# A change to a kernel

A Trainium2 kernel in raw Bass. Each change is traced through the code before it is run; then its result is given, and at the end why.

## The inputs

The reference program's inputs, by name, type and shape:

~~~text
x: float32 [64, 256, 512]
ctx_1024: float32 [64, 256, 512]
g_xattn: float32 [1]
g_ffn: float32 [1]
L0_xattn_ffn_w: float32 [512, 512]
L0_xattn_ffn_b: float32 [512]
L0_ffn_W_r: float32 [512, 512]
L0_ffn_W_k: float32 [512, 512]
L0_ffn_W_v: float32 [512, 512]
L0_ffn_mu_r: float32 [512]
L0_ffn_mu_k: float32 [512]
~~~

## The kernel

This version passes the check below. Parts that the changes do not touch are left out, as marked.

~~~python
from contextlib import ExitStack
import concourse.bass as bass
from concourse import mybir
F32 = mybir.dt.float32
F32R = mybir.dt.float32r
ALU = mybir.AluOpType
ACT = mybir.ActivationFunctionType
AX_X = mybir.AxisListType.X
P = 128
HEADS = 16
LN_EPS = 1e-5
def flamingo_block(nc, x, ctx_in, ctx_t, g_xattn, g_ffn, w_t, bias, mu, out):
    NB, T, D = x.shape
    HD = D // HEADS
    NU = T // P
    KC = D // P
    GR = P // HD
    CH = HEADS // GR
    SCALE = float(HD) ** -0.5
    assert NU == 2 and KC == 4 and GR == 4 and CH == 4 and HD == 32
    QK = 3 * HD
    ST = QK + 1
    es = ExitStack()
    with es:
        def sb(name, shape, dt=F32):
            return es.enter_context(nc.sbuf_tensor(name, shape, dt))
# ... lines 27 to 45 stand in the diff
        xn = sb("xn", [P, NU, D])
        xt = sb("xt", [P, KC, T + 1])
        xd = sb("xd", [P, KC, T])
        xm = sb("xm", [P, KC, T])
        xr_hi = sb("xr_hi", [P, KC, T], F32R)
        xr_lo = sb("xr_lo", [P, KC, T], F32R)
        xk_hi = sb("xk_hi", [P, KC, T], F32R)
        xk_lo = sb("xk_lo", [P, KC, T], F32R)
        ka_hi = sb("ka_hi", [P, KC, T], F32R)
        ka_lo = sb("ka_lo", [P, KC, T], F32R)
# ... lines 56 to 58 left out
        ident_r = sb("ident_r", [P, P], F32R)
# ... lines 60 to 78 left out
        bank = [es.enter_context(nc.psum_tensor(f"bank{n}", [P, 512], F32)) for n in range(8)]
        s_bank, st_bank, pv_bank, dense_bank, tp_bank = bank[0:2], bank[2:4], bank[4], bank[5:7], bank[7]
        x_loaded = sem("x_loaded")
        v_loaded = sem("v_loaded")
        k_loaded = sem("k_loaded")
# ... lines 84 to 96 left out
        rstd_ready = sem("rstd_ready")
        x_normed = sem("x_normed")
# ... lines 99 to 107 stand in the diff
        s_maxed = sem("s_maxed")
        m_turned = sem("m_turned")
        m_copied = sem("m_copied")
        st_ready = sem("st_ready")
# ... lines 112 to 118 stand in the diff
        o_hi_ready = sem("o_hi_ready")
        o_lo_ready = sem("o_lo_ready")
# ... lines 121 to 128 left out
        rstd2_ready = sem("rstd2_ready")
        xn_ready = sem("xn_ready")
        xn_turned = sem("xn_turned")
        xt_ready = sem("xt_ready")
        xd_ready = sem("xd_ready")
        xk_ready = sem("xk_ready")
        xk_hi_ready = sem("xk_hi_ready")
        xk_lo_ready = sem("xk_lo_ready")
        xr_ready = sem("xr_ready")
        xr_hi_ready = sem("xr_hi_ready")
        xr_lo_ready = sem("xr_lo_ready")
        kt_ready = sem("kt_ready")
        kt_relued = sem("kt_relued")
        ka_ready = sem("ka_ready")
        ka_hi_ready = sem("ka_hi_ready")
        ka_lo_ready = sem("ka_lo_ready")
# ... lines 145 to 149 left out
        def after(eng, s, value):
            if not isinstance(value, int) or value > 0:
                eng.wait_ge(s, value)
        def on(b):
            return not isinstance(b, int) or 0 <= b < NB
        def half_weight(w, n):
            return w[n // 2][:, 2 * (n % 2):2 * (n % 2) + 2, :].rearrange("p c n -> p (c n)")
# ... lines 157 to 163 stand in the diff
                iteration(pair * 2 - 7, 1)
            for i in range(NB - 2, NB + 3):
# ... lines 166 to 168 left out
        def _(sp):
            def load_w(i):
                if isinstance(i, int) and i == -1:
                    sp.wait_ge(setup_dve, 1)
                    sp.dma_start(b_rows[1:2, :].bitcast(F32), b_low.bitcast(F32)).then_inc(b_low_moved, 16)
                    sp.wait_ge(b_low_moved, 16)
                    sp.wait_ge(setup_act, 3)
                    for n in range(8):
                        sp.dma_start(w_raw[n].rearrange("p (c n) -> p c n", c=2),
                                     w_t[n // 2].rearrange("(h c p) n -> h p c n", h=2, p=P)[n % 2]
# ... lines 179 to 197 stand in the diff
                    sp.dma_start(q_st[QK:QK + 1, c, :, :].bitcast(F32),
                                 m_t[0:GR, :].bitcast(F32)).then_inc(m_moved[c % 2], 16)
# ... lines 200 to 209 stand in the diff
                                     ).then_inc(o_moved, 16)
            def store(b, par):
                if on(b):
# ... lines 213 to 236 stand in the diff
                sp.dma_start(gates[:, n:n + 1],
                             gate.rearrange("(a n) -> a n", a=1).broadcast_to([P, 1])).then_inc(setup_loaded, 16)
            sp.dma_start(b_raw, bias.rearrange("(a n) -> a n", a=1)).then_inc(setup_loaded, 16)
            pipeline(sp, iteration)
            sp.wait_ge(stored, 16 * NB)
        @block.gpsimd
        def _(pool):
# ... lines 244 to 248 left out
            def rstd_1(b):
                if on(b):
                    pool.wait_ge(var_ready, b + 1)
                    after(pool, x_normed, NU * b)
                    nc.gpsimd.tensor_tensor(rstd[:, 0, :], ve[:, 0, :], mhalf[:, 0:1].broadcast_to([P, NU]),
                                            ALU.pow).then_inc(rstd_ready, 1)
            def rstd_2(b, u):
                if on(b):
                    pool.wait_ge(var2_ready, NU * b + u + 1)
# ... lines 258 to 274 stand in the diff
                    after(pool, pv_ready, CH * b + c)
# ... lines 276 to 283 stand in the diff
                                            by_tile(o_hi, u).bitcast(F32), ALU.subtract).then_inc(o_lo_ready, 1)
            def x_diff(b, u):
                if on(b):
                    pool.wait_ge(xt_ready, NU * b + u + 1)
                    after(pool, xr_hi_ready, b)
                    after(pool, xr_lo_ready, b)
                    nc.gpsimd.tensor_tensor(xd[:, :, P * u:P * u + P], xt[:, :, 1 + P * u:1 + P * u + P],
                                            xt[:, :, P * u:P * u + P], ALU.subtract).then_inc(xd_ready, 1)
            def xk_low(b, half):
                if on(b):
                    pool.wait_ge(xk_ready, 2 * b + half + 1)
                    pool.wait_ge(xk_hi_ready, 2 * b + half + 1)
                    after(pool, kt_ready, 2 * b)
                    part = slice(2 * half, 2 * half + 2)
                    nc.gpsimd.tensor_tensor(xk_lo[:, part, :], xm[:, part, :], xk_hi[:, part, :].bitcast(F32),
                                            ALU.subtract).then_inc(xk_lo_ready, 1)
            def xr_low(b):
                if on(b):
                    pool.wait_ge(xr_ready, b + 1)
                    pool.wait_ge(xr_hi_ready, b + 1)
                    after(pool, r_ready, NU * b)
                    nc.gpsimd.tensor_tensor(xr_lo[:, :, :], xd[:, :, :], xr_hi[:, :, :].bitcast(F32),
                                            ALU.subtract).then_inc(xr_lo_ready, 1)
            def ka_square(b, half):
                if on(b):
                    pool.wait_ge(kt_relued, 2 * b + half + 1)
                    part = xm[:, 2 * half:2 * half + 2, :]
                    nc.gpsimd.tensor_tensor(part, part, part, ALU.mult).then_inc(ka_ready, 1)
            def ka_low(b, half):
                if on(b):
                    pool.wait_ge(ka_ready, 2 * b + half + 1)
                    pool.wait_ge(ka_hi_ready, 2 * b + half + 1)
                    after(pool, vv_ready, NU * b)
                    nc.gpsimd.tensor_tensor(ka_lo[:, 2 * half:2 * half + 2, :], xm[:, 2 * half:2 * half + 2, :],
                                            ka_hi[:, 2 * half:2 * half + 2, :].bitcast(F32),
# ... lines 319 to 335 stand in the diff
                rstd_2(i - 1, 1)
                x_diff(i - 1, 0)
# ... lines 338 to 352 stand in the diff
        def _(act):
            act.wait_ge(setup_pool, 2)
            nc.scalar.activation(ident_r[:, :], ident_raw, ACT.Copy).then_inc(setup_act, 1)
# ... lines 356 to 358 left out
            nc.scalar.activation(b_rows[0:1, :], b_raw, ACT.Copy).then_inc(setup_act, 1)
            def split_high(i, n):
                if isinstance(i, int) and i == 0:
                    act.wait_ge(w_loaded[n], 16)
                    nc.scalar.activation(half_weight(w_hi, n), w_raw[n], ACT.Copy).then_inc(w_hi_ready, 1)
# ... lines 364 to 366 left out
            def load_x1(b, par):
                if on(b):
                    after(act, stored, 16 * (b - 1))
                    act.dma_start(x1[:, par, :, :], x[b].rearrange("(u p) d -> p u d", p=P)).then_inc(x1_loaded, 16)
            def load_v(b):
                if on(b):
                    after(act, pv_ready, CH * b)
# ... lines 374 to 399 stand in the diff
                    if isinstance(b, int) and b == 0 and n == GR:
                        act.wait_ge(w_lo_ready, 2)
                    if n % GR == 0:
# ... lines 403 to 411 stand in the diff
            def z_relu(b, u):
                if on(b):
                    act.wait_ge(z_ready, NU * b + u + 1)
                    after(act, xn_turned, NU * (b - 1) + u + 1)
                    nc.scalar.activation(xn[:, u, :], dense_bank[u][:, :], ACT.Relu).then_inc(z_relued, 1)
            def xt_copy(b, u):
                if on(b):
                    act.wait_ge(xn_turned, NU * b + u + 1)
                    after(act, xr_ready, b)
                    nc.scalar.activation(xt[:, :, 1 + P * u:1 + P * u + P],
                                         tp_bank[:, :].rearrange("p (c t) -> p c t", c=KC),
                                         ACT.Copy).then_inc(xt_ready, 1)
            def xk_high(b, half):
                if on(b):
                    act.wait_ge(xk_ready, 2 * b + half + 1)
                    after(act, kt_ready, 2 * b)
                    part = slice(2 * half, 2 * half + 2)
# ... lines 429 to 440 left out
            def ka_high(b, half):
                if on(b):
                    act.wait_ge(ka_ready, 2 * b + half + 1)
                    after(act, vv_ready, NU * b)
                    nc.scalar.activation(ka_hi[:, 2 * half:2 * half + 2, :], xm[:, 2 * half:2 * half + 2, :],
                                         ACT.Copy).then_inc(ka_hi_ready, 1)
            def r_tanh(b, u):
                if on(b):
                    act.wait_ge(r_ready, NU * b + u + 1)
                    after(act, out_ready, NU * (b - 1) + u + 1)
                    nc.scalar.activation(th[:, u, :], dense_bank[u][:, :], ACT.Tanh,
# ... lines 452 to 511 stand in the diff
        def _(dve):
            nc.vector.memset(b_rows[:, :].bitcast(F32), 0.0)
# ... lines 514 to 516 left out
            nc.vector.memset(k_st[QK:P, :, :, :].bitcast(F32), 1.0).then_inc(setup_ones, 1)
            def split_low(i, n):
                if isinstance(i, int) and i == 0:
                    dve.wait_ge(w_hi_ready, n + 1)
                    nc.vector.tensor_tensor(half_weight(w_lo, n), w_raw[n], half_weight(w_hi, n).bitcast(F32),
                                            ALU.subtract).then_inc(w_lo_ready, 1)
            def stats_1(b):
                if on(b):
                    dve.wait_ge(x_loaded, 16 * GR * (b + 1))
                    for u in range(NU):
                        last = nc.vector.bn_stats(st6[:, 0, u, :], x_ln[:, u, :])
                    last.then_inc(stat1, 1)
                    dve.wait_ge(stat1, b + 1)
                    nc.vector.memset(carrier[:, :], 0.0)
                    for u in range(NU):
                        last = nc.vector.bn_aggr(mv[:, 0, u, :], st6[:, 0, u, :])
                    last.then_inc(mv1, 1)
                    dve.wait_ge(mv1, b + 1)
                    after(dve, rstd_ready, b)
                    nc.vector.tensor_scalar(ve[:, 0, :], mv[:, 0, :, 1], LN_EPS, None, ALU.add).then_inc(var_ready, 1)
            def norm_1(b):
                if on(b):
                    dve.wait_ge(rstd_ready, b + 1)
                    for u in range(NU):
                        nc.vector.tensor_scalar(x_ln[:, u, :], x_ln[:, u, :], mv[:, 0, u, 0:1], rstd[:, 0, u:u + 1],
                                                ALU.subtract, ALU.mult).then_inc(x_normed, 1)
# ... lines 543 to 552 stand in the diff
                    nc.vector.tensor_scalar(v_pos[:, :, :], v_pos[:, :, :], 0.0, None, ALU.max).then_inc(v_ready, 1)
            def head_max(b, n):
                if on(b):
                    dve.wait_ge(s_ready, HEADS * b + n + 1)
                    c = n // GR
                    if n % GR == 0:
                        after(dve, m_turned, CH * b + c - 1)
# ... lines 560 to 562 left out
            def copy_m(b, c):
                if on(b):
# ... lines 565 to 580 stand in the diff
                    dve.wait_ge(x1_loaded, 16 * (b + 1))
                    nc.vector.scalar_tensor_tensor(out=x1[:, par, u, :], in0=xn[:, u, :], scalar=tg[:, 0:1],
                                                   in1=x1[:, par, u, :], op0=ALU.mult, op1=ALU.add).then_inc(x1_ready, 1)
                    dve.wait_ge(x1_ready, NU * b + u + 1)
                    nc.vector.bn_stats(st6[:, 1, u, :], x1[:, par, u, :]).then_inc(stat2, 1)
# ... lines 586 to 589 left out
                    after(dve, rstd2_ready, NU * (b - 1) + u + 1)
# ... lines 591 to 597 left out
            def mix_k(b):
                if on(b):
                    dve.wait_ge(xd_ready, NU * (b + 1))
                    after(dve, ka_lo_ready, 2 * b)
                    for half in range(2):
                        for c in (2 * half, 2 * half + 1):
                            last = nc.vector.scalar_tensor_tensor(out=xm[:, c, :], in0=xd[:, c, :],
# ... lines 605 to 607 left out
            def mix_r(b):
                if on(b):
                    dve.wait_ge(xk_ready, 2 * (b + 1))
                    for c in range(KC):
                        last = nc.vector.scalar_tensor_tensor(out=xd[:, c, :], in0=xd[:, c, :], scalar=mu_sb[:, 0, c:c + 1],
                                                              in1=xt[:, c, 0:T], op0=ALU.mult, op1=ALU.add)
                    last.then_inc(xr_ready, 1)
            def finish(b, u, par):
                if on(b):
                    dve.wait_ge(vv_ready, NU * b + u + 1)
                    dve.wait_ge(th_ready, NU * b + u + 1)
                    nc.vector.scalar_tensor_tensor(out=th[:, u, :], in0=th[:, u, :], scalar=1.0,
                                                   in1=dense_bank[u][:, :], op0=ALU.add, op1=ALU.mult).then_inc(y_ready, 1)
                    dve.wait_ge(y_ready, NU * b + u + 1)
                    nc.vector.scalar_tensor_tensor(out=x1[:, par, u, :], in0=th[:, u, :], scalar=tgh[:, 0:1],
                                                   in1=x1[:, par, u, :], op0=ALU.mult, op1=ALU.add).then_inc(out_ready, 1)
            def iteration(i, par):
# ... lines 625 to 673 stand in the diff
            dve.wait_ge(setup_dve, 2)
            pipeline(dve, iteration)
        @block.tensor
        def _(pe):
# ... lines 678 to 685 left out
            def freed(*copies):
                for s, b, per, k in copies:
# ... lines 688 to 701 stand in the diff
                    pe.wait_ge(s_maxed, HEADS * b + GR * c + GR)
                    freed(*users)
                    for u in range(NU):
                        mm = nc.tensor.transpose(tp_bank[0:GR, P * u:P * u + P].bitcast(F32R),
                                                 m_nat[:, c % 2, u, :], ident_r[:, :])
                    mm.then_inc(m_turned, 1)
            def turn_xn(b, u, *users):
                if on(b):
                    pe.wait_ge(xn_ready, NU * b + u + 1)
                    freed(*users)
                    for c in range(KC):
                        mm = nc.tensor.transpose(tp_bank[:, P * c:P * c + P], xn[:, u, P * c:P * c + P],
                                                 ident_r[:, :].bitcast(F32))
                    mm.then_inc(xn_turned, 1)
            def scores(b, n):
# ... lines 717 to 725 stand in the diff
                                              k_st[0:QK, c, g, :], start=True, stop=True)
                    mm.then_inc(s_ready, 1)
            def shifted_scores(b, n):
                if on(b):
# ... lines 730 to 732 left out
                    after(pe, exp_ready, HEADS * b + n - 1)
                    for v in range(NU):
                        mm = nc.tensor.matmul(st_bank[n % 2][:, T * v:T * v + T], k_st[0:ST, c, g, P * v:P * v + P],
# ... lines 736 to 747 left out
            def denominators(b, c):
                if on(b):
# ... lines 750 to 755 left out
                    for n, per_head in enumerate(sums):
                        for g, moving in enumerate(per_head):
                            mm = nc.tensor.matmul(pv_bank[HD * g:HD * g + HD, T:2 * T], ones_r[:, 0:HD].bitcast(F32),
                                                  moving, start=(n == 0), stop=(n == len(sums) - 1))
                    mm.then_inc(pv_ready, 1)
            def product(dst, lhs, rhs, first, last):
                for n, (a, c) in enumerate(((0, 0), (1, 0), (0, 1))):
                    mm = nc.tensor.matmul(dst, lhs[a], rhs[c], start=first and n == 0, stop=last and n == 2)
                return mm
            def project(b, u, part, *users):
                if on(b):
# ... lines 767 to 771 left out
                    rows = slice(P * u, P * u + P)
                    mm = product(dense_bank[u][:, :], (o_hi[:, part, rows], o_lo[:, part, rows]),
# ... lines 774 to 776 left out
            def receptance(b, u, part, *users):
                if on(b):
# ... lines 779 to 782 left out
                    rows = slice(P * u, P * u + P)
                    mm = product(dense_bank[u][:, :], (xr_hi[:, part, rows], xr_lo[:, part, rows]),
# ... lines 785 to 787 left out
            def key(b, half, part, *users):
                if on(b):
# ... lines 790 to 797 left out
                    for kc in (2 * (part % 2), 2 * (part % 2) + 1):
                        mm = product(dense_bank[half][:, T * m:T * m + T],
# ... lines 800 to 803 left out
            def value(b, u, part, *users):
                if on(b):
# ... lines 806 to 810 left out
                    rows = slice(P * u, P * u + P)
                    mm = product(dense_bank[u][:, :], (ka_hi[:, part, rows], ka_lo[:, part, rows]),
                                 (w_hi[W_V][:, part, :], w_lo[W_V][:, part, :]), part == 0, part == KC - 1)
                    if part == KC - 1:
                        mm.then_inc(vv_ready, 1)
            def iteration(i, par):
                def dense(q, part):
                    b1, b2, u = i - 1, i - 2, q % 2
                    if q < 2:
                        key(b2, u, part, (y_ready, i - 3, NU, u + 1), (z_relued, b2, NU, u + 1))
                    elif q < 4:
                        project(b1, u, part, (kt_relued, b2, 2, u + 1))
                    elif q < 6:
# ... lines 824 to 850 stand in the diff
                scores(i, 7)
# ... lines 852 to 869 stand in the diff
                shifted_scores(i, 4)
                dense(2, 0)
                scores(i, 11)
                dense(2, 1)
                shifted_scores(i, 5)
                dense(2, 2)
# ... lines 876 to 916 stand in the diff
                dense(6, 1)
# ... lines 918 to 931 stand in the diff
                scores(i + 1, 6)
                dense(7, 3)
            pipeline(pe, iteration)
def kernel(**inputs):
# ... lines 936 to 941 left out
    ctx_t = ctx_in.reshape(nb, t, HEADS, d // HEADS).transpose(0, 3, 2, 1)
# ... lines 943 to 965 left out
~~~

## The check

Each version is built for the chip and then run in the instruction-level simulator with its race detector on. The run must end, and the outputs must be finite and agree with the reference within bounds. A version can fail by a data race, a semaphore race, a deadlock, NaN or inf, wrong values, a read of memory that it has not written, or a refusal by the build. The simulator fills memory that was never written with NaN and refuses most reads of bytes that still belong to an earlier tile. The race detector takes semaphore waits and drains, with what follows from them, as order. Queue order serves between TensorE's matmuls and transposes, except in the row-tile case below; on another engine it does not order a compute instruction's write after an earlier compute instruction's read, whatever the distance. It also counts as data races, when nothing orders them, two engines on one PSUM bank and 32-partition quadrant, reads included; two matmuls from different row tiles of one tiling mode into one bank and quadrant; and two Pool instructions in which different Q7 cores both read or both write the same 16 partitions, the cores being counted from each operand's start partition. A wait on an engine's compute instruction covers its earlier compute instructions. Most reads of SBUF or PSUM bytes last written under another tensor's name are refused, padding included.

## Change 1, to the kernel above

~~~diff
--- before.py
+++ after.py
@@ -27,19 +27,27 @@
         def sem(name):
             return es.enter_context(nc.semaphore(name))
         o_dram = nc.dram_tensor("o_dram", [CH, GR, HD, GR, T // GR], F32, kind="Internal").ap()
+        den_dram = nc.dram_tensor("den_dram", [2, GR, 2 * GR, T // GR], F32, kind="Internal").ap()
+        rden_dram = nc.dram_tensor("rden_dram", [2, GR, 2 * GR, T // GR], F32, kind="Internal").ap()
+        q_dram = nc.dram_tensor("q_dram", [2, 2, P, CH, T], F32, kind="Internal").ap()
+        k_dram = nc.dram_tensor("k_dram", [2, 2, P, CH, T], F32, kind="Internal").ap()
         w_hi = [sb(f"w_hi{n}", [P, KC, D], F32R) for n in range(4)]
         w_lo = [sb(f"w_lo{n}", [P, KC, D], F32R) for n in range(4)]
         W_X, W_R, W_K, W_V = range(4)
         x_ln = sb("x_ln", [P, NU, D])
-        q_nat = sb("q_nat", [P, NU, HEADS, 3, HD], F32R)
+        q_low_t = sb("q_low_t", [P, NU, CH, P])
         v_pos = sb("v_pos", [P, NU, D])
-        k_raw = sb("k_raw", [P, GR, T])
+        k_raw = sb("k_raw", [P, CH, T])
+        k_high_t = sb("k_high_t", [P, CH, T])
         k_st = sb("k_st", [P, CH, GR, T], F32R)
         q_st = sb("q_st", [P, CH, GR, T], F32R)
         probs = sb("probs", [P, 2, GR, NU, T])
         p_sum = sb("p_sum", [P, GR, T])
-        o_val = sb("o_val", [P, T])
+        o_val = sb("o_val", [P, 2 * T])
         o_mv = sb("o_mv", [P, 2 * GR, T // GR])
+        rd_mv = sb("rd_mv", [P, 2 * GR, T // GR])
+        den = sb("den", [P, 2 * T // P * GR])
+        rden = sb("rden", [P, 2 * T // P * GR])
         o_hi = sb("o_hi", [P, KC, T], F32R)
         o_lo = sb("o_lo", [P, KC, T], F32R)
         x1 = sb("x1", [P, 2, NU, D])
@@ -99,9 +107,10 @@
         q_hi_ready = sem("q_hi_ready")
         q_lo_ready = sem("q_lo_ready")
         q_turned = sem("q_turned")
-        q_stacked = sem("q_stacked")
+        q_written = sem("q_written")
+        k_written = sem("k_written")
+        stacked = [sem(f"stacked{c}") for c in range(CH)]
         v_ready = sem("v_ready")
-        k_pos = sem("k_pos")
         k_hi_ready = sem("k_hi_ready")
         k_lo_ready = sem("k_lo_ready")
         s_ready = sem("s_ready")
@@ -112,7 +121,11 @@
         exp_ready = sem("exp_ready")
         p_summed = sem("p_summed")
         pv_ready = sem("pv_ready")
+        den_moved = sem("den_moved")
         rden_ready = sem("rden_ready")
+        rden_written = sem("rden_written")
+        rd_moved = sem("rd_moved")
+        o_scaled = sem("o_scaled")
         o_ready = sem("o_ready")
         o_written = sem("o_written")
         o_moved = sem("o_moved")
@@ -157,7 +170,7 @@
         def by_tile(o, u):
             return o[:, :, P * u:P * u + P].rearrange("p k (g a) -> p k g a", g=2 * GR)
         def pipeline(eng, iteration):
-            for i in range(-1, 4):
+            for i in range(-2, 4):
                 iteration(i, i % 2)
             with eng.Fori(6, NB // 2 + 3) as pair:
                 iteration(pair * 2 - 8, 0)
@@ -179,19 +192,43 @@
                                      ).then_inc(w_loaded[n], 16)
             def load_x(b):
                 if on(b):
-                    after(sp, q_lo_ready, 2 * b)
-                    after(sp, q_hi_ready, 2 * b)
+                    after(sp, q_written, 64 * b)
                     for m in range(GR):
                         part = slice(P // 2 * (m % 2), P // 2 * (m % 2) + P // 2)
                         sp.dma_start(x_ln[part, m // 2, :],
                                      x[b].rearrange("(a k m) d -> m k a d", k=KC, m=GR)[m]).then_inc(x_loaded, 16)
-            def load_k(b, c):
-                if on(b):
-                    after(sp, k_hi_ready, CH * b + c)
-                    after(sp, k_lo_ready, CH * b + c)
+            def load_k(b):
+                if on(b):
+                    after(sp, k_written, 32 * b)
+                    for g in range(GR):
+                        sp.dma_start(k_raw[HD * g:HD * g + HD, :, :],
+                                     ctx_t[b].rearrange("f (c g) t -> g f c t", g=GR)[g]).then_inc(k_loaded, 16)
+            def write_qk(b, par):
+                if on(b):
+                    sp.wait_ge(q_hi_ready, NU * (b + 1))
+                    sp.wait_ge(q_lo_ready, NU * (b + 1))
+                    after(sp, s_ready, HEADS * (b - 1))
+                    for u in range(NU):
+                        for half, tile in enumerate((x_ln[:, u, :].rearrange("p (c t) -> p c t", c=CH),
+                                                     q_low_t[:, u, :, :])):
+                            sp.dma_start(q_dram[par, half][:, :, P * u:P * u + P], tile).then_inc(q_written, 16)
+                    sp.wait_ge(k_hi_ready, b + 1)
+                    sp.wait_ge(k_lo_ready, b + 1)
+                    for half, tile in enumerate((k_high_t, k_raw)):
+                        sp.dma_start(k_dram[par, half], tile[:, :, :]).then_inc(k_written, 16)
+            def stack(b, c, par):
+                if on(b):
+                    sp.wait_ge(q_written, 64 * (b + 1))
+                    sp.wait_ge(k_written, 32 * (b + 1))
+                    after(sp, st_ready, HEADS * (b - 1) + GR * c + GR)
                     for r in range(3):
-                        sp.dma_start(k_raw[HD * r:HD * r + HD, :, :],
-                                     ctx_t[b][:, GR * c:GR * c + GR, :]).then_inc(k_loaded, 16)
+                        rows = slice(HD * r, HD * r + HD)
+                        sp.dma_start(k_st[rows, c, :, :].bitcast(F32),
+                                     k_dram[par, r // 2].rearrange("(g f) c t -> c f g t", g=GR)[c]
+                                     ).then_inc(stacked[c], 16)
+                        sp.dma_start(q_st[rows, c, :, :].bitcast(F32),
+                                     q_dram[par, r % 2].rearrange("(g f) c t -> c f g t", g=GR)[c]
+                                     ).then_inc(stacked[c], 16)
             def move_m(b, c):
                 if on(b):
                     sp.wait_ge(m_copied, CH * b + c + 1)
@@ -200,10 +237,36 @@
             def write_o(b, c):
                 if on(b):
                     sp.wait_ge(o_ready, CH * b + c + 1)
-                    sp.dma_start(o_dram[c].rearrange("g f m r -> (g f) (m r)"), o_val[:, :]).then_inc(o_written, 16)
+                    sp.dma_start(o_dram[c].rearrange("g f m r -> (g f) (m r)"), o_val[:, 0:T]).then_inc(o_written, 16)
+                    if c % 2 == 0:
+                        after(sp, den_moved, 16 * (NU * (b - 1) + c // 2 + 1))
+                    sp.dma_start(den_dram[c // 2][:, GR * (c % 2):GR * (c % 2) + GR, :].rearrange("m g r -> g m r"),
+                                 o_val[0:P:HD, T:2 * T].rearrange("g (m r) -> g m r", m=GR)).then_inc(o_written, 16)
+            def read_den(b, u):
+                if on(b):
+                    sp.wait_ge(o_written, 32 * (CH * b + 2 * u + 2))
+                    after(sp, rden_ready, NU * b + u)
+                    sp.dma_start(den[:, :], den_dram[u].rearrange("m h (s w) -> (m h s) w", w=2 * T // P * GR)
+                                 ).then_inc(den_moved, 16)
+            def write_rden(b, u):
+                if on(b):
+                    sp.wait_ge(rden_ready, NU * b + u + 1)
+                    after(sp, rd_moved, 16 * GR * (NU * (b - 1) + u + 1))
+                    sp.dma_start(rden_dram[u].rearrange("m h (s w) -> (m h s) w", w=2 * T // P * GR),
+                                 rden[:, :]).then_inc(rden_written, 16)
+            def read_rd(b, u):
+                if on(b):
+                    sp.wait_ge(rden_written, 16 * (NU * b + u + 1))
+                    after(sp, o_scaled, NU * b + u)
+                    for m in range(GR):
+                        sp.dma_start(rd_mv[HD * m:HD * m + HD, :, :].rearrange("p h r -> p (h r)"),
+                                     rden_dram[u, m:m + 1].rearrange("m h r -> m (h r)").broadcast_to([HD, 2 * T])
+                                     ).then_inc(rd_moved, 16)
             def read_o(b, u):
                 if on(b):
-                    sp.wait_ge(o_written, 16 * (CH * b + 2 * u + 2))
+                    sp.wait_ge(o_written, 32 * (CH * b + 2 * u + 2))
+                    after(sp, o_hi_ready, NU * b + u)
+                    after(sp, o_lo_ready, NU * b + u)
                     for m in range(GR):
                         sp.dma_start(o_mv[HD * m:HD * m + HD, :, :],
                                      o_dram[2 * u:2 * u + 2, :, :, m, :].rearrange("c g f r -> f (c g) r")
@@ -213,24 +276,31 @@
                     sp.wait_ge(out_ready, NU * (b + 1))
                     sp.dma_start(out[b].rearrange("(u p) d -> p u d", p=P), x1[:, par, :, :]).then_inc(stored, 16)
             def iteration(i, par):
-                load_k(i, 3)
+                load_x(i + 2)
+                load_k(i + 2)
+                stack(i, 3, par)
                 store(i - 3, 1 - par)
                 move_m(i, 1)
                 write_o(i - 1, 3)
+                read_den(i - 1, 1)
                 read_o(i - 1, 1)
-                load_k(i + 1, 0)
+                stack(i + 1, 0, 1 - par)
+                write_rden(i - 1, 1)
+                read_rd(i - 1, 1)
                 move_m(i, 2)
                 write_o(i, 0)
-                load_k(i + 1, 1)
-                load_x(i + 2)
+                stack(i + 1, 1, 1 - par)
+                write_qk(i + 2, par)
                 move_m(i, 3)
                 write_o(i, 1)
-                load_k(i + 1, 2)
+                read_den(i, 0)
+                stack(i + 1, 2, 1 - par)
+                read_o(i, 0)
                 move_m(i + 1, 0)
                 load_w(i)
-                read_o(i, 0)
+                write_rden(i, 0)
+                read_rd(i, 0)
                 write_o(i, 2)
-            load_x(0)
             sp.dma_start(mu_sb[:, 0, :], mu[0]).then_inc(setup_loaded, 16)
             sp.dma_start(mu_sb[:, 1, :], mu[1]).then_inc(setup_loaded, 16)
             for n, gate in enumerate((g_xattn, g_ffn)):
@@ -258,17 +328,6 @@
                     after(pool, xn_ready, NU * (b - 1) + u + 1)
                     nc.gpsimd.tensor_tensor(rstd[:, 1, u:u + 1], ve[:, 1, u:u + 1], mhalf[:, 0:1],
                                             ALU.pow).then_inc(rstd2_ready, 1)
-            def k_low(b, c, *before):
-                if on(b):
-                    for batch, s, count in before:
-                        if on(batch):
-                            after(pool, s, count)
-                    pool.wait_ge(k_pos, CH * b + c + 1)
-                    pool.wait_ge(k_hi_ready, CH * b + c + 1)
-                    rows = slice(2 * HD, 3 * HD)
-                    nc.gpsimd.tensor_tensor(k_st[rows, c, :, :], k_raw[rows, :, :], k_st[rows, c, :, :].bitcast(F32),
-                                            ALU.subtract).then_inc(k_lo_ready, 1)
-                    pool.wait_ge(k_lo_ready, CH * b + c + 1)
             def p_add(b, c, half):
                 if on(b):
                     pool.wait_ge(exp_ready, HEADS * b + GR * c + 2 * half + 2)
@@ -276,8 +335,14 @@
                     two = slice(2 * half, 2 * half + 2)
                     nc.gpsimd.tensor_tensor(p_sum[:, two, :], probs[:, c % 2, two, 0, :], probs[:, c % 2, two, 1, :],
                                             ALU.add).then_inc(p_summed, 1)
+            def o_scale(b, u):
+                if on(b):
+                    pool.wait_ge(o_moved, 16 * GR * (NU * b + u + 1))
+                    pool.wait_ge(rd_moved, 16 * GR * (NU * b + u + 1))
+                    nc.gpsimd.tensor_tensor(o_mv[:, :, :], o_mv[:, :, :], rd_mv[:, :, :], ALU.mult).then_inc(o_scaled, 1)
             def o_low(b, u):
                 if on(b):
+                    pool.wait_ge(o_scaled, NU * b + u + 1)
                     pool.wait_ge(o_hi_ready, NU * b + u + 1)
                     after(pool, z_ready, NU * (b - 1) + u + 1)
                     nc.gpsimd.tensor_tensor(by_tile(o_lo, u), o_mv[:, :, :].rearrange("p g (k a) -> p k g a", k=KC),
@@ -319,17 +384,13 @@
                                             ALU.subtract).then_inc(ka_lo_ready, 1)
             def iteration(i, par):
                 rstd_1(i + 1)
-                k_low(i, 3,
-                      (i + 1, rstd_ready, i + 2), (i - 1, o_lo_ready, 2 * (i - 1) + 1))
                 ka_square(i - 2, 0)
                 p_add(i, 0, 0)
                 ka_square(i - 2, 1)
                 p_add(i, 0, 1)
+                xr_low(i - 2)
+                o_scale(i - 1, 1)
                 o_low(i - 1, 1)
-                xr_low(i - 2)
-                k_low(i + 1, 0,
-                      (i - 2, xr_lo_ready, i - 1), (i - 1, o_lo_ready, 2 * (i - 1) + 2),
-                      (i, p_summed, 6 * i + 2), (i - 2, ka_ready, 2 * (i - 2) + 2))
                 rstd_2(i - 1, 0)
                 p_add(i, 1, 0)
                 p_add(i, 1, 1)
@@ -338,15 +399,11 @@
                 ka_low(i - 2, 0)
                 ka_low(i - 2, 1)
                 x_diff(i - 1, 1)
-                k_low(i + 1, 1,
-                      (i - 1, xd_ready, 2 * (i - 1) + 2), (i - 2, ka_lo_ready, 2 * (i - 2) + 2),
-                      (i - 1, rstd2_ready, 2 * (i - 1) + 2), (i, p_summed, 6 * i + 4))
                 p_add(i, 2, 0)
                 p_add(i, 2, 1)
                 xk_low(i - 1, 0)
                 xk_low(i - 1, 1)
-                k_low(i + 1, 2,
-                      (i - 1, xk_lo_ready, 2 * (i - 1) + 2), (i, p_summed, 6 * i + 6))
+                o_scale(i, 0)
                 o_low(i, 0)
             pipeline(pool, iteration)
         @block.scalar
@@ -374,26 +431,13 @@
                     act.dma_start(v_pos[:, :, :], ctx_in[b].rearrange("(v p) d -> p v d", p=P)).then_inc(v_loaded, 16)
             def q_high(b, u):
                 if on(b):
-                    act.wait_ge(x_normed, NU * b + u + 1)
-                    after(act, q_turned, 2 * CH * b)
-                    xu = x_ln[:, u, :].rearrange("p (h f) -> p h f", h=HEADS)
-                    nc.scalar.activation(q_nat[:, u, :, 0, :], xu, ACT.Relu)
-                    nc.scalar.activation(q_nat[:, u, :, 2, :], xu, ACT.Relu).then_inc(q_hi_ready, 1)
-            def q_stack(b, c, u):
-                if on(b):
-                    act.wait_ge(q_turned, 2 * CH * b + 2 * c + u + 1)
-                    after(act, st_ready, HEADS * (b - 1) + GR * c + GR)
-                    nc.scalar.activation(q_st[0:QK, c, :, P * u:P * u + P],
-                                         tp_bank[0:QK, :].rearrange("p (g t) -> p g t", g=GR),
-                                         ACT.Copy).then_inc(q_stacked, 1)
-            def k_high(b, c):
-                if on(b):
-                    act.wait_ge(k_loaded, 48 * (CH * b + c + 1))
-                    after(act, st_ready, HEADS * (b - 1) + GR * c + GR)
-                    nc.scalar.activation(k_st[0:QK, c, :, :], k_raw[0:QK, :, :], ACT.Relu).then_inc(k_hi_ready, 1)
-                    rows = slice(2 * HD, 3 * HD)
-                    act.wait_ge(k_hi_ready, CH * b + c + 1)
-                    nc.scalar.activation(k_raw[rows, :, :], k_raw[rows, :, :], ACT.Relu).then_inc(k_pos, 1)
+                    act.wait_ge(q_turned, NU * b + u + 1)
+                    nc.scalar.activation(x_ln[:, u, :].bitcast(F32R), tp_bank[:, :], ACT.Relu).then_inc(q_hi_ready, 1)
+            def k_high(b):
+                if on(b):
+                    act.wait_ge(k_loaded, 16 * GR * (b + 1))
+                    after(act, k_written, 32 * b)
+                    nc.scalar.activation(k_high_t[:, :, :].bitcast(F32R), k_raw[:, :, :], ACT.Relu).then_inc(k_hi_ready, 1)
             def exponent(b, n):
                 if on(b):
                     act.wait_ge(st_ready, HEADS * b + n + 1)
@@ -403,9 +447,14 @@
                         after(act, pv_ready, CH * b + n // GR - 1)
                     nc.scalar.activation(probs[:, n // GR % 2, n % GR, :, :].rearrange("p v t -> p (v t)"),
                                          st_bank[n % 2][:, :], ACT.Exp, scale=SCALE).then_inc(exp_ready, 1)
+            def o_copy(b, c):
+                if on(b):
+                    act.wait_ge(pv_ready, CH * b + c + 1)
+                    after(act, o_written, 32 * (CH * b + c))
+                    nc.scalar.activation(o_val[:, :], pv_bank[:, :], ACT.Copy).then_inc(o_ready, 1)
             def o_high(b, u):
                 if on(b):
-                    act.wait_ge(o_moved, 16 * GR * (NU * b + u + 1))
+                    act.wait_ge(o_scaled, NU * b + u + 1)
                     after(act, z_ready, NU * (b - 1) + u + 1)
                     nc.scalar.activation(by_tile(o_hi, u), o_mv[:, :, :].rearrange("p g (k a) -> p k g a", k=KC),
                                          ACT.Copy).then_inc(o_hi_ready, 1)
@@ -452,60 +501,53 @@
                                          scale=0.5).then_inc(th_ready, 1)
             def iteration(i, par):
                 weights_split(i)
-                q_stack(i, 2, 1)
                 exponent(i, 0)
                 exponent(i, 1)
                 split_high(i, 0)
-                k_high(i, 3)
-                q_stack(i, 3, 0)
                 load_x1(i - 1, 1 - par)
                 exponent(i, 2)
                 split_high(i, 1)
+                o_copy(i - 1, 3)
                 kt_relu(i - 2, 0)
-                q_stack(i, 3, 1)
                 split_high(i, 2)
                 load_v(i)
-                q_high(i + 1, 0)
                 split_high(i, 3)
                 exponent(i, 3)
                 exponent(i, 4)
                 kt_relu(i - 2, 1)
-                q_high(i + 1, 1)
-                o_high(i - 1, 1)
                 exponent(i, 5)
                 split_high(i, 4)
                 xr_high(i - 2)
+                o_high(i - 1, 1)
                 exponent(i, 6)
                 split_high(i, 5)
                 z_relu(i - 1, 0)
-                q_stack(i + 1, 0, 0)
-                k_high(i + 1, 0)
+                q_high(i + 2, 0)
                 exponent(i, 7)
+                o_copy(i, 0)
                 split_high(i, 6)
-                q_stack(i + 1, 0, 1)
+                k_high(i + 2)
+                q_high(i + 2, 1)
                 exponent(i, 8)
                 split_high(i, 7)
                 ka_high(i - 2, 0)
                 z_relu(i - 1, 1)
-                q_stack(i + 1, 1, 0)
                 ka_high(i - 2, 1)
                 exponent(i, 9)
                 xt_copy(i - 1, 0)
                 exponent(i, 10)
                 r_tanh(i - 2, 0)
                 xt_copy(i - 1, 1)
-                k_high(i + 1, 1)
                 exponent(i, 11)
-                q_stack(i + 1, 1, 1)
+                o_copy(i, 1)
                 exponent(i, 12)
                 xk_high(i - 1, 0)
                 r_tanh(i - 2, 1)
                 exponent(i, 13)
                 xk_high(i - 1, 1)
-                k_high(i + 1, 2)
-                q_stack(i + 1, 2, 0)
                 exponent(i, 14)
                 exponent(i, 15)
+                o_copy(i, 2)
                 o_high(i, 0)
             pipeline(act, iteration)
         @block.vector
@@ -543,10 +585,16 @@
             def q_low(b, u):
                 if on(b):
                     dve.wait_ge(q_hi_ready, NU * b + u + 1)
-                    nc.vector.scalar_tensor_tensor(out=q_nat[:, u, :, 1, :],
-                                                   in0=x_ln[:, u, :].rearrange("p (h f) -> p h f", h=HEADS), scalar=0.0,
-                                                   in1=q_nat[:, u, :, 0, :].bitcast(F32), op0=ALU.max,
-                                                   op1=ALU.subtract).then_inc(q_lo_ready, 1)
+                    after(dve, q_written, 64 * b)
+                    nc.vector.scalar_tensor_tensor(out=q_low_t[:, u, :, :].rearrange("p c t -> p (c t)").bitcast(F32R),
+                                                   in0=tp_bank[:, :], scalar=0.0, in1=x_ln[:, u, :],
+                                                   op0=ALU.max, op1=ALU.subtract).then_inc(q_lo_ready, 1)
+            def k_low(b):
+                if on(b):
+                    dve.wait_ge(k_hi_ready, b + 1)
+                    nc.vector.scalar_tensor_tensor(out=k_raw[:, :, :].bitcast(F32R), in0=k_raw[:, :, :], scalar=0.0,
+                                                   in1=k_high_t[:, :, :], op0=ALU.max,
+                                                   op1=ALU.subtract).then_inc(k_lo_ready, 1)
             def relu_v(b):
                 if on(b):
                     dve.wait_ge(v_loaded, 16 * (b + 1))
@@ -565,16 +613,11 @@
                     dve.wait_ge(m_turned, CH * b + c + 1)
                     after(dve, m_moved[(c + 1) % 2], 16 * (2 * b + (c + 1) // 2))
                     nc.vector.tensor_copy(m_t[0:GR, :], tp_bank[0:GR, 0:T]).then_inc(m_copied, 1)
-            def norm_o(b, c):
-                if on(b):
-                    dve.wait_ge(pv_ready, CH * b + c + 1)
-                    after(dve, o_written, 16 * (CH * b + c))
-                    if c % 2 == 1:
-                        after(dve, o_lo_ready, NU * b + c // 2)
-                    nc.vector.reciprocal(o_val[:, :], pv_bank[:, T:2 * T]).then_inc(rden_ready, 1)
-                    dve.wait_ge(rden_ready, CH * b + c + 1)
-                    nc.vector.tensor_tensor(o_val[:, :], pv_bank[:, 0:T], o_val[:, :],
-                                            ALU.mult).then_inc(o_ready, 1)
+            def recip_o(b, u):
+                if on(b):
+                    dve.wait_ge(den_moved, 16 * (NU * b + u + 1))
+                    after(dve, rden_written, 16 * (NU * b + u))
+                    nc.vector.reciprocal(rden[:, :], den[:, :]).then_inc(rden_ready, 1)
             def add_x(b, u, par):
                 if on(b):
                     dve.wait_ge(z_relued, NU * b + u + 1)
@@ -625,49 +668,47 @@
                 head_max(i, 7)
                 finish(i - 3, 1, 1 - par)
                 copy_m(i, 1)
-                norm_o(i - 1, 3)
                 mix_r(i - 2)
                 split_low(i, 0)
                 head_max(i, 8)
-                norm_1(i + 1)
+                stats_1(i + 2)
                 split_low(i, 1)
                 head_max(i, 9)
+                relu_v(i)
                 head_max(i, 10)
+                recip_o(i - 1, 1)
+                norm_1(i + 2)
                 split_low(i, 2)
-                q_low(i + 1, 0)
                 head_max(i, 11)
-                relu_v(i)
                 split_low(i, 3)
                 head_max(i, 12)
                 split_low(i, 4)
                 copy_m(i, 2)
-                q_low(i + 1, 1)
-                norm_o(i, 0)
                 head_max(i, 13)
+                q_low(i + 2, 0)
                 head_max(i, 14)
                 add_x(i - 1, 0, 1 - par)
                 split_low(i, 5)
                 split_low(i, 6)
+                q_low(i + 2, 1)
                 head_max(i, 15)
                 norm_2(i - 1, 0, 1 - par)
                 add_x(i - 1, 1, 1 - par)
                 copy_m(i, 3)
                 norm_2(i - 1, 1, 1 - par)
+                k_low(i + 2)
                 head_max(i + 1, 0)
                 split_low(i, 7)
-                norm_o(i, 1)
                 head_max(i + 1, 1)
                 head_max(i + 1, 2)
                 mix_k(i - 1)
                 head_max(i + 1, 3)
                 copy_m(i + 1, 0)
                 head_max(i + 1, 4)
-                stats_1(i + 2)
+                recip_o(i, 0)
                 finish(i - 2, 0, par)
                 head_max(i + 1, 5)
-                norm_o(i, 2)
                 head_max(i + 1, 6)
-            stats_1(0)
             dve.wait_ge(setup_act, 3)
             nc.vector.tensor_tensor(b_low, b_raw, b_rows[0:1, :].bitcast(F32), ALU.subtract).then_inc(setup_dve, 1)
             nc.vector.tensor_scalar(tgh[:, :], tg[:, 1:2], 0.5, None, ALU.mult).then_inc(setup_dve, 1)
@@ -688,14 +729,13 @@
                     if on(b):
                         after(pe, s, b * per + k)
                         break
-            def turn_q(b, c, u, *users):
-                if on(b):
-                    pe.wait_ge(q_hi_ready, NU * b + u + 1)
-                    pe.wait_ge(q_lo_ready, NU * b + u + 1)
+            def turn_q(b, u, *users):
+                if on(b):
+                    pe.wait_ge(x_normed, NU * b + u + 1)
                     freed(*users)
-                    for g in range(GR):
-                        mm = nc.tensor.transpose(tp_bank[0:QK, P * g:P * g + P].bitcast(F32R),
-                                                 q_nat[:, u, GR * c + g, :, :], ident_r[:, :])
+                    for c in range(KC):
+                        mm = nc.tensor.transpose(tp_bank[:, P * c:P * c + P], x_ln[:, u, P * c:P * c + P],
+                                                 ident_r[:, :].bitcast(F32))
                     mm.then_inc(q_turned, 1)
             def turn_m(b, c, *users):
                 if on(b):
@@ -717,9 +757,7 @@
                 if on(b):
                     c, g = n // GR, n % GR
                     if g == 0:
-                        pe.wait_ge(q_stacked, 2 * CH * b + 2 * c + 2)
-                        pe.wait_ge(k_hi_ready, CH * b + c + 1)
-                        pe.wait_ge(k_lo_ready, CH * b + c + 1)
+                        pe.wait_ge(stacked[c], 16 * 6 * (b + 1))
                     after(pe, s_maxed, HEADS * b + n - 1)
                     for u in range(NU):
                         mm = nc.tensor.matmul(s_bank[n % 2][:, T * u:T * u + T], q_st[0:QK, c, g, P * u:P * u + P],
@@ -824,27 +862,24 @@
                         receptance(b2, u, part, (z_relued, b1, NU, u + 1), (kt_relued, b2, 2, u + 1))
                     else:
                         value(b2, u, part, (th_ready, b2, NU, u + 1))
-                turns = [("q", i, 2, 1), ("m", i, 1, 0), ("q", i, 3, 0), ("q", i, 3, 1),
-                         ("m", i, 2, 0), ("q", i + 1, 0, 0), ("q", i + 1, 0, 1), ("q", i + 1, 1, 0),
-                         ("x", i - 1, 0, 0), ("m", i, 3, 0), ("x", i - 1, 0, 1), ("q", i + 1, 1, 1),
-                         ("m", i + 1, 0, 0), ("q", i + 1, 2, 0)]
-                def copy_of(kind, b, c, u):
+                turns = [("m", i, 1), ("m", i, 2), ("q", i + 2, 0), ("q", i + 2, 1),
+                         ("x", i - 1, 0), ("m", i, 3), ("x", i - 1, 1), ("m", i + 1, 0)]
+                def copy_of(kind, b, n):
                     if kind == "q":
-                        return q_stacked, b, 2 * CH, 2 * c + u + 1
+                        return q_lo_ready, b, NU, n + 1
                     if kind == "m":
-                        return m_copied, b, CH, c + 1
-                    return xt_ready, b, NU, u + 1
+                        return m_copied, b, CH, n + 1
+                    return xt_ready, b, NU, n + 1
                 def turn(n):
-                    kind, b, c, u = turns[n]
+                    kind, b, part = turns[n]
                     users = [copy_of(*t) for t in reversed(turns[:n])]
-                    users += [copy_of(t[0], t[1] - 1, *t[2:]) for t in reversed(turns)]
+                    users += [copy_of(t[0], t[1] - 1, t[2]) for t in reversed(turns)]
                     if kind == "q":
-                        turn_q(b, c, u, *users)
+                        turn_q(b, part, *users)
                     elif kind == "m":
-                        turn_m(b, c, *users)
+                        turn_m(b, part, *users)
                     else:
-                        turn_xn(b, u, *users)
-                turn(0)
+                        turn_xn(b, part, *users)
                 shifted_scores(i, 0)
                 weights_split(i)
                 dense(0, 0)
@@ -852,18 +887,16 @@
                 dense(0, 1)
                 shifted_scores(i, 1)
                 values(i - 1, 3)
-                turn(1)
+                turn(0)
                 denominators(i - 1, 3)
                 dense(0, 2)
                 scores(i, 8)
                 dense(0, 3)
-                turn(2)
                 shifted_scores(i, 2)
                 scores(i, 9)
                 dense(1, 0)
                 dense(1, 1)
                 shifted_scores(i, 3)
-                turn(3)
                 dense(1, 2)
                 scores(i, 10)
                 dense(1, 3)
@@ -876,41 +909,39 @@
                 scores(i, 12)
                 dense(2, 3)
                 values(i, 0)
-                turn(4)
+                turn(1)
                 denominators(i, 0)
                 shifted_scores(i, 6)
-                turn(5)
                 dense(3, 0)
                 scores(i, 13)
+                turn(2)
                 shifted_scores(i, 7)
                 dense(3, 1)
                 dense(3, 2)
                 scores(i, 14)
-                turn(6)
+                turn(3)
                 dense(3, 3)
                 shifted_scores(i, 8)
                 dense(4, 0)
                 scores(i, 15)
-                turn(7)
                 dense(4, 1)
                 shifted_scores(i, 9)
                 dense(4, 2)
                 values(i, 1)
-                turn(8)
+                turn(4)
                 scores(i + 1, 0)
                 dense(4, 3)
-                turn(9)
+                turn(5)
                 shifted_scores(i, 10)
                 dense(5, 0)
                 denominators(i, 1)
-                turn(10)
+                turn(6)
                 scores(i + 1, 1)
                 dense(5, 1)
                 shifted_scores(i, 11)
                 dense(5, 2)
                 scores(i + 1, 2)
                 dense(5, 3)
-                turn(11)
                 shifted_scores(i, 12)
                 dense(6, 0)
                 scores(i + 1, 3)
@@ -918,14 +949,13 @@
                 shifted_scores(i, 13)
                 dense(6, 2)
                 values(i, 2)
-                turn(12)
+                turn(7)
                 scores(i + 1, 4)
                 dense(6, 3)
                 shifted_scores(i, 14)
                 dense(7, 0)
                 scores(i + 1, 5)
                 denominators(i, 2)
-                turn(13)
                 dense(7, 1)
                 shifted_scores(i, 15)
                 dense(7, 2)
~~~

### Trace

1. The diff, hunk by hunk.
 - Buffers: `q_nat` is removed. `q_low_t`, `k_high_t`, `rd_mv`, `den`, `rden` and four DRAM scratch tensors are added, and `o_val` doubles.
 - Semaphores: `q_stacked` and `k_pos` are removed. `q_written`, `k_written`, `stacked[c]`, `den_moved`, `rden_written`, `rd_moved` and `o_scaled` are added.
 - `pipeline` starts at -2.
 - SP: `load_k` takes a whole batch. `write_qk`, `stack`, `read_den`, `write_rden` and `read_rd` are new, and `load_x(i + 2)` moves to the head.
 - Pool: `k_low` is removed and `o_scale` added. The iteration still begins `rstd_1(i + 1)`.
 - ACT: `q_high` reads `tp_bank`, `k_high` is per batch, `o_copy` is new and the stack copies go.
 - DVE: `q_low`, `k_low` and `recip_o` are new or changed, `norm_o` is removed. `stats_1(i + 2)` moves early, `norm_1(i + 1)` becomes `norm_1(i + 2)`, and the prologue `stats_1(0)` goes.
 - PE: `turn_q` transposes `x_ln`, `scores` waits on `stacked[c]`, and `turns` has 8 entries.

2. Space. `q_nat` gives back 2·16·96·4 = 12288 bytes per partition. Added are 4096 (`q_low_t`), 4096 (`k_high_t`), 1024 (`o_val`), 2048 (`rd_mv`) and 64 + 64, which is 11392. `k_raw` keeps 4096. The total shrinks.

3. Layouts. Does the stacking keep high, low, high for q and high, high, low for k? `r % 2` gives 0, 1, 0 and `r // 2` gives 0, 0, 1, as the removed code had. Transposed chunk c has row 32g + f for head 4c + g. `"(g f) c t -> c f g t"` indexed by c gives [32, 4, 256], the shape of `q_st[rows, c, :, :]`. `load_k` puts f of head (c g) at row 32g + f, so the k side matches. `den_dram[u]` holds 4·8·64 = 2048 values, and `den` is [128, 16]. This closes.

4. Semaphore totals. `write_qk` issues 4 q DMAs (64) and 2 k DMAs (32) per batch, matching `64 * b` and `32 * b`. `stack` issues 6 DMAs on `stacked[c]`, matching `16 * 6 * (b + 1)`. The next `stack` on the same c waits for `st_ready` up to 16(b-1)+4c+4, which PE reaches after its own `stacked[c]` wait. Reuse of `q_dram[par]` after two batches waits `s_ready` at 16(b-1), the end of the scores of b-2. The Trainium skill says only the full DMA count means the data landed, and every wait here is for a full total.

5. `tp_bank`. `q_high` waits `q_turned`, `q_low` waits `q_hi_ready`, and the next transpose waits `q_lo_ready` through `freed`. At i = -1, `turn(2)` (q of batch 1, part 0) finds the previous trip's q entry, batch 0 part 1: `q_lo_ready` >= 2. `turn(7)` finds batch 1 part 1: value 4. For i = 0, `turn(0)` finds `m_copied` >= 1. No two engines meet in the bank.

6. `ident_r`. The old `turn_q` got order from ACT through `q_hi_ready`. Is it lost? The new one waits `x_normed`, incremented by DVE after `dve.wait_ge(setup_act, 3)`, and ACT's first setup increment is on the `ident_r` copy. It closes.

7. The layer-norm chain. DVE in trip i runs `stats_1(i + 2)`, which increments `var_ready` to i+3. It then reaches `norm_1(i + 2)`, which does `dve.wait_ge(rstd_ready, b + 1)`, so it needs i+3. Only `rstd_1` increments `rstd_ready`. Pool's trip i calls `rstd_1(i + 1)`, whose increment brings the count to i+2. All of Pool's iteration is printed and it has no other `rstd_1`. So the increment to i+3 comes at the head of Pool's trip i+1. Can Pool finish trip i while DVE stands at `norm_1(i + 2)`?

8. First trips.
 - i = -2: DVE does `stats_1(0)`, then `norm_1(0)` waits for 1. Every Pool call in trip -2 is off. In trip -1 it runs `rstd_1(0)` on `var_ready` >= 1. DVE goes on.
 - i = -1: DVE does `stats_1(1)`, then `norm_1(1)` waits for 2. Pool's remaining calls in trip -1 concern batches -3 to -1, all off. Trip 0 begins with `rstd_1(1)`, which waits `var_ready` >= 2 and `x_normed` >= 2, both reached. DVE goes on.

9. i = 0. DVE runs `stats_1(2)` (`var_ready` = 3), `head_max(0, 9)`, `relu_v(0)` and `head_max(0, 10)`. `recip_o(-1, 1)` is off. Then `norm_1(2)` waits `rstd_ready` >= 3, which stands at 2. Pool must finish trip 0 to reach `rstd_1(2)`. Its trip 0 holds `p_add(0, 0..2, ...)`, then `o_scale(0, 0)`, then `o_low(0, 0)`.

10. `o_scale(0, 0)` has `pool.wait_ge(rd_moved, 16 * GR * (NU * b + u + 1))`, so 64. Only `read_rd(0, 0)` on SP can supply it, after `rden_written` >= 16. That comes from `write_rden(0, 0)`, which waits `rden_ready` >= 1. That increment is `recip_o(0, 0)`, whose call `recip_o(i, 0)` stands near the end of DVE's trip 0, far behind `norm_1(2)`. The cycle is DVE `norm_1(2)` → Pool `rstd_1(2)` → Pool `o_scale(0, 0)` → SP `read_rd(0, 0)` → `write_rden(0, 0)` → DVE `recip_o(0, 0)` → behind `norm_1(2)`. Each queue is in program order, so nothing escapes it.

11. Is there an earlier arc too? `p_add(0, 2, 1)` waits `exp_ready` >= 12. `turn_m(0, 2)` waits `s_maxed` >= 12, and `head_max(0, 11)` is printed after `norm_1(2)`. The wait joining that shift to `shifted_scores` is in left-out lines, so step 10 carries the proof alone. Is batch 2 present? `pipeline` runs i up to 3 and then a Fori from i = 4 before NB-2, so NB is well above 2 and `on(2)` holds.

12. Could the batches before the stall raise something else? `load_x(1)` waits `q_written` 64. `k_high(1)` waits `k_written` 32. `k_low` overwrites `k_raw` after `k_hi_ready`. `q_low(1)` waits `q_written` 64 before `q_low_t`. In `o_copy(0, 0)` the wait is `pv_ready` 1, and later ones wait for `o_written`. `bn_stats` reads precede the in-place norm through `stat1`. No unordered pair shows. When `pv_bank` is freed stands in left-out lines.

13. Weighing. Data layout, counts and bank hand-overs close. `norm_1` moved one batch ahead while Pool's `rstd_1(i + 1)` stayed, which closes a cycle of waits in trip 0 on every schedule. The forecast is that DVE, Pool and SP stop on one another and the run never ends.

Verdict before the run: it deadlocks (chance of passing: 3 in 100).

### Result

The version deadlocked.

~~~text
DeadlockException: Deadlock detected!
simulate(): machine quiescent with 17 timeline(s) still parked — deadlock:
  core 0 I-1220: parked on SemWait { wait: SyncWait { sync_type: semaphore, id: 145, ant_name: Some("pv_ready"), wait_mode: sem_ge_imm, wait_value: Some(1), wait_reg: None }, receive_overhead_ns: 35 }
  core 0 I-163: parked on SemWait { wait: SyncWait { sync_type: semaphore, id: 141, ant_name: Some("m_copied"), wait_mode: sem_ge_imm, wait_value: Some(3), wait_reg: None }, receive_overhead_ns: 0 }
  core 0 I-1916: parked on SemWait { wait: SyncWait { sync_type: semaphore, id: 142, ant_name: Some("st_ready"), wait_mode: sem_ge_imm, wait_value: Some(7), wait_reg: None }, receive_overhead_ns: 8 }
  core 0 I-3004: parked on SemWait { wait: SyncWait { sync_type: semaphore, id: 124, ant_name: Some("rstd_ready"), wait_mode: sem_ge_imm, wait_value: Some(3), wait_reg: None }, receive_overhead_ns: 7 }
[cut]
~~~

## Trying a fix

Steps 7 to 10 found this fault. I-3004, parked on `rstd_ready` >= 3, is the `norm_1(2)` wait. `m_copied` >= 3 needs `copy_m(0, 2)`, queued behind it. The printed message is cut. Pool has to serve batch i + 2 within trip i, before `o_scale(i, 0)`.

~~~diff
--- before.py
+++ after.py
@@ -384,5 +384,5 @@
                                             ALU.subtract).then_inc(ka_lo_ready, 1)
             def iteration(i, par):
-                rstd_1(i + 1)
+                rstd_1(i + 2)
                 ka_square(i - 2, 0)
                 p_add(i, 0, 0)
~~~

At the head of Pool's trip i, `rstd_1(i + 2)` needs only `stats_1(i + 2)` and the previous trip's `norm_1(i + 1)`. DVE reaches `stats_1(i + 2)` after `head_max(i, 8)`, for which PE needs no `p_add` or `ka_square` of this trip. Trip -2 now serves batch 0. Counts and space stay the same. The remaining risk is a fault the early stall hid, in the DRAM stacking, the denominators or left-out waits; the printed waits close. Chance of passing: 80 in 100.

The patched version passed the check.

The run confirms that `rstd_1(i + 2)` at Pool's head cures the deadlock; the patched version was not run on a chip. The bound "before `o_scale(i, 0)`" is too late: the call has to come before `p_add(i, 1, 0)`. From trip 1 on it also has to come before `rstd_2(i - 1, 0)`, which stands just ahead of that call. The lines that increment `var2_ready` are left out, but they belong to the second norm's stage `add_x`, and DVE calls it for batch i - 1 behind `norm_1(i + 2)`. With the patch `ka_square(i - 2, 0)` and `p_add(i, 0, 0)` also wait behind `stats_1(i + 2)`; just before `p_add(i, 0, 1)` would serve too, untested.

## Why change 1 failed

Pool stops before the call that step 10 names. `p_add(0, 1, 0)` waits for `pv_ready` 1, which is the printed wait of that name. ACT's `o_copy(0, 0)` waits for the same count, but ACT has not reached it: it stands at `exponent(0, 6)`, the printed wait for `st_ready` 7. That increment comes from `denominators(0, 0)`, which PE issues behind `turn(1)`, the transpose of m for (0, 2). `turn_m` waits `s_maxed` for 12, so it needs `head_max(0, 11)`, which stands behind `norm_1(2)` on DVE. The circle met first is DVE, Pool, PE, DVE.

Before the change `norm_1(i + 1)` was paired with `rstd_1(i + 1)` at the head of Pool's same trip, and `stats_1(i + 2)` stood late in DVE's trip, so that batch i + 1 had its statistics from the trip before. Pool's part depended on nothing behind `norm_1`.

The rule comes from the code: each queue meets its waits in program order. The Trainium skill's page on debugging hangs lists unsatisfiable semaphore waits as a cause, so a chip would hang too.

The trace in hindsight. The forecast before the first run was right, and steps 7 to 9 decided it. Step 10's cycle is real in the code, but Pool stops earlier, at `p_add(0, 1, 0)`.

Step 11 is false in "step 10 carries the proof alone": the left-out wait is not needed, since the printed PE order `turn(1)`, `denominators(i, 0)`, `shifted_scores(i, 6)` makes the join.

Step 13 is false in "DVE, Pool and SP stop on one another": PE closes the circle met first, and SP is only held up by it.

Step 12 left the freeing of `pv_bank` to left-out lines; the patched version's pass settles that doubt for the simulator.

To carry over. When a producer and consumer stage is moved one batch ahead on one engine, find where its partner on another engine now stands. Then follow every wait that stands ahead of the partner through the in-order queues, PE's included: none of them may need work queued behind the wait for the partner.
